# Expert first layer: all hidden chunks computed directly in transposed layout, hidden accumulators spread over four PSUM banks

A Trainium2 kernel in raw Bass, reviewed for correctness before it was run.

## The reference

~~~python
import numpy as np
import jax
import jax.numpy as jnp
def _softmax(x, axis=-1):
    return jax.nn.softmax(x, axis=axis)
def _gelu(x):
    return jax.nn.gelu(x, approximate=True)
def _silu(x):
    return jax.nn.silu(x)
def _sigmoid(x):
    return jax.nn.sigmoid(x)
def _layernorm(x, axis=-1, eps=1e-05):
    m = jnp.mean(x, axis=axis, keepdims=True)
    v = jnp.var(x, axis=axis, keepdims=True)
    return (x - m) / jnp.sqrt(v + eps)
def _scatter_add(tgt, idx, src, axis=0):
    return tgt.at[idx].add(src)
def _segment_sum(src, seg, n):
    return jax.ops.segment_sum(src, seg, n)
kernel_name = 'mk_decoder_preln_d1_seqx_r4_4040d3'
def setup_inputs(seed: int=0):
    np.random.seed(seed)
    _w = jnp.asarray
    def _rec_inputs():
        import jax
        import jax.numpy as jnp
        _rk = jax.random.key(seed)
        x = -0.0002928 + 1 * jax.random.normal(jax.random.fold_in(_rk, 1), (16, 128, 256), jnp.float32)
        _lenS = 128 - jax.random.randint(jax.random.fold_in(_rk, 7), (16,), 0, max(1, 128 // 4) + 1, jnp.int32)
        _lenS2 = 128 - jax.random.randint(jax.random.fold_in(_rk, 8), (16,), 0, max(1, 128 // 4) + 1, jnp.int32)
        _ctx_1024P = jax.random.normal(jax.random.fold_in(_rk, 11), (16, 16, 256), jnp.float32)
        _ctx_1024c = jax.random.dirichlet(jax.random.fold_in(_rk, 511), 0.3 * jnp.ones((16,), jnp.float32), (16, 128))
        _ctx_1024t = jnp.einsum('bsk,bkd->bsd', _ctx_1024c, _ctx_1024P)
        _ctx_1024t = _ctx_1024t * jax.lax.rsqrt(jnp.mean(jnp.square(_ctx_1024t)) + 1e-12) * 0.953939
        ctx_1024 = -1.39393e-06 + 0.999914 * (_ctx_1024t + 0.3 * jax.random.normal(jax.random.fold_in(_rk, 611), (16, 128, 256), jnp.float32))
        return (x, ctx_1024)
    x, ctx_1024 = _rec_inputs()
    def _L0_attn_setup():
        import jax, jax.numpy as jnp
        import numpy as np
        def _rope_cos_sin(m, d, dtype=jnp.float32):
            i = jnp.arange(d // 2, dtype=dtype)
            theta = jnp.power(jnp.asarray(10000.0, dtype), -2.0 * (i - 1.0) / d)
            pos = jnp.arange(m, dtype=dtype)
            ang = pos[:, None] * theta[None, :]
            return (jnp.cos(ang), jnp.sin(ang))
        def _rotate(t, cos, sin):
            te = t[..., 0::2]
            to = t[..., 1::2]
            re = te * cos + to * sin
            ro = -te * sin + to * cos
            return jnp.stack((re, ro), axis=-1).reshape(t.shape)
        key = jax.random.key(seed)
        k1, k2, k3, k4 = jax.random.split(key, 4)
        b, m, d = (4, 512, 256)
        scale = 1.0 / np.sqrt(d)
        return {'x': jax.random.normal(k1, (b, m, d), dtype=jnp.float32), 'w_q': jax.random.normal(k2, (d, d), dtype=jnp.float32) * scale, 'w_k': jax.random.normal(k3, (d, d), dtype=jnp.float32) * scale, 'w_v': jax.random.normal(k4, (d, d), dtype=jnp.float32) * scale}
    _L0_attn_all = _L0_attn_setup()
    _L0_attn_in = {k: v for k, v in _L0_attn_all.items() if k in ('w_q', 'w_k', 'w_v')}
    del _L0_attn_all
    def _L0_xattn_setup():
        import jax, jax.numpy as jnp
        import numpy as np
        B, L, D_MODEL = (2, 512, 256)
        HEADS, DH, K = (8, 128, 64)
        DILATIONS = np.array([1, 1, 2, 2, 4, 4, 8, 8], dtype=np.int32)
        key = jax.random.key(seed)
        ks = jax.random.split(key, 8)
        s_in = 1.0 / np.sqrt(D_MODEL)
        s_c = 1.0 / np.sqrt(HEADS * DH)
        return {'query': jax.random.normal(ks[0], (B, L, D_MODEL), dtype=jnp.float32), 'key': jax.random.normal(ks[1], (B, L, D_MODEL), dtype=jnp.float32), 'value': jax.random.normal(ks[2], (B, L, D_MODEL), dtype=jnp.float32), 'Wq': jax.random.uniform(ks[3], (HEADS, DH, D_MODEL), minval=-s_in, maxval=s_in), 'bq': jnp.zeros((HEADS, DH), dtype=jnp.float32), 'Wk': jax.random.uniform(ks[4], (HEADS, DH, D_MODEL), minval=-s_in, maxval=s_in), 'bk': jnp.zeros((HEADS, DH), dtype=jnp.float32), 'Wv': jax.random.uniform(ks[5], (HEADS, DH, D_MODEL), minval=-s_in, maxval=s_in), 'bv': jnp.zeros((HEADS, DH), dtype=jnp.float32), 'Wc': jax.random.uniform(ks[6], (D_MODEL, HEADS * DH), minval=-s_c, maxval=s_c), 'bc': jnp.zeros((D_MODEL,), dtype=jnp.float32)}
    _L0_xattn_all = _L0_xattn_setup()
    _L0_xattn_in = {k: v for k, v in _L0_xattn_all.items() if k in ('Wq', 'bq', 'Wk', 'bk', 'Wv', 'bv', 'Wc', 'bc')}
    del _L0_xattn_all
    def _L0_ffn_setup():
        import jax, jax.numpy as jnp
        import numpy as np
        B, F, D, H, E, K = (4, 512, 256, 512, 8, 2)
        key = jax.random.key(seed)
        ks = jax.random.split(key, 9)
        sc = lambda k, shape, fan_in: jax.random.normal(k, shape, jnp.float32) * fan_in ** (-0.5)
        return {'x': jax.random.normal(ks[0], (B, F, D), jnp.float32), 'rw1': sc(ks[1], (D, D), D), 'rb1': jnp.zeros((D,), jnp.float32), 'rw2': sc(ks[2], (D, E), D), 'rb2': jnp.zeros((E,), jnp.float32), 'ew1': sc(ks[3], (E, D, H), D), 'eb1': jnp.zeros((E, H), jnp.float32), 'ew2': sc(ks[4], (E, H, D), H), 'eb2': jnp.zeros((E, D), jnp.float32)}
    _L0_ffn_all = _L0_ffn_setup()
    _L0_ffn_in = {k: v for k, v in _L0_ffn_all.items() if k in ('rw1', 'rb1', 'rw2', 'rb2', 'ew1', 'eb1', 'ew2', 'eb2')}
    del _L0_ffn_all
    return {'x': x, 'ctx_1024': ctx_1024, 'L0_attn_w_q': _L0_attn_in['w_q'], 'L0_attn_w_k': _L0_attn_in['w_k'], 'L0_attn_w_v': _L0_attn_in['w_v'], 'L0_xattn_Wq': _L0_xattn_in['Wq'], 'L0_xattn_bq': _L0_xattn_in['bq'], 'L0_xattn_Wk': _L0_xattn_in['Wk'], 'L0_xattn_bk': _L0_xattn_in['bk'], 'L0_xattn_Wv': _L0_xattn_in['Wv'], 'L0_xattn_bv': _L0_xattn_in['bv'], 'L0_xattn_Wc': _L0_xattn_in['Wc'], 'L0_xattn_bc': _L0_xattn_in['bc'], 'L0_ffn_rw1': _L0_ffn_in['rw1'], 'L0_ffn_rb1': _L0_ffn_in['rb1'], 'L0_ffn_rw2': _L0_ffn_in['rw2'], 'L0_ffn_rb2': _L0_ffn_in['rb2'], 'L0_ffn_ew1': _L0_ffn_in['ew1'], 'L0_ffn_eb1': _L0_ffn_in['eb1'], 'L0_ffn_ew2': _L0_ffn_in['ew2'], 'L0_ffn_eb2': _L0_ffn_in['eb2']}
def reference(x, ctx_1024, L0_attn_w_q, L0_attn_w_k, L0_attn_w_v, L0_xattn_Wq, L0_xattn_bq, L0_xattn_Wk, L0_xattn_bk, L0_xattn_Wv, L0_xattn_bv, L0_xattn_Wc, L0_xattn_bc, L0_ffn_rw1, L0_ffn_rb1, L0_ffn_rw2, L0_ffn_rb2, L0_ffn_ew1, L0_ffn_eb1, L0_ffn_ew2, L0_ffn_eb2):
    import jax
    import jax.numpy as jnp
    def _L0_attn_ref(x, w_q, w_k, w_v):
        import jax, jax.numpy as jnp
        import numpy as np
        def _rope_cos_sin(m, d, dtype=jnp.float32):
            i = jnp.arange(d // 2, dtype=dtype)
            theta = jnp.power(jnp.asarray(10000.0, dtype), -2.0 * (i - 1.0) / d)
            pos = jnp.arange(m, dtype=dtype)
            ang = pos[:, None] * theta[None, :]
            return (jnp.cos(ang), jnp.sin(ang))
        def _rotate(t, cos, sin):
            te = t[..., 0::2]
            to = t[..., 1::2]
            re = te * cos + to * sin
            ro = -te * sin + to * cos
            return jnp.stack((re, ro), axis=-1).reshape(t.shape)
        b, m, d = x.shape
        q = jnp.einsum('bmd,ed->bme', x, w_q)
        k = jnp.einsum('bmd,ed->bme', x, w_k)
        v = jnp.einsum('bmd,ed->bme', x, w_v)
        cos, sin = _rope_cos_sin(m, d, x.dtype)
        q_rot = _rotate(q, cos, sin)
        k_rot = _rotate(k, cos, sin)
        scores = jnp.einsum('bqd,bkd->bqk', q_rot, k_rot) / jnp.sqrt(jnp.asarray(d, x.dtype))
        causal = jnp.tril(jnp.ones((m, m), dtype=bool))
        scores = jnp.where(causal[None], scores, jnp.asarray(-jnp.inf, scores.dtype))
        attn = jax.nn.softmax(scores, axis=-1)
        return jnp.einsum('bqk,bkd->bqd', attn, v)
    def _L0_xattn_ref(query, key, value, Wq, bq, Wk, bk, Wv, bv, Wc, bc):
        import jax, jax.numpy as jnp
        import numpy as np
        B, L, D_MODEL = (2, 512, 256)
        HEADS, DH, K = (8, 128, 64)
        DILATIONS = np.array([1, 1, 2, 2, 4, 4, 8, 8], dtype=np.int32)
        Lq = query.shape[-2]
        q = jnp.einsum('bld,hed->bhle', query, Wq) + bq[:, None, :]
        k = jnp.einsum('bld,hed->bhle', key, Wk) + bk[:, None, :]
        v = jnp.einsum('bld,hed->bhle', value, Wv) + bv[:, None, :]
        offsets = jnp.arange(K) - (K - 1) // 2
        dil = jnp.asarray(DILATIONS)
        idx = jnp.arange(Lq)[None, :, None] + offsets[None, None, :] * dil[:, None, None]
        valid = (idx >= 0) & (idx < Lq)
        idxc = jnp.clip(idx, 0, Lq - 1)
        gather = jax.vmap(lambda xh, ih: xh[:, ih], in_axes=(1, 0), out_axes=1)
        k_win = gather(k, idxc)
        v_win = gather(v, idxc)
        scores = jnp.einsum('bhld,bhlkd->bhlk', q, k_win)
        scores = jnp.where(valid[None], scores, jnp.asarray(-1000000000.0, scores.dtype))
        attn = jax.nn.softmax(scores, axis=-1)
        out = jnp.einsum('bhlk,bhlkd->bhld', attn, v_win)
        out = out.transpose(0, 2, 1, 3).reshape(out.shape[0], Lq, HEADS * DH)
        return out @ Wc.T + bc
    def _L0_ffn_ref(x, rw1, rb1, rw2, rb2, ew1, eb1, ew2, eb2):
        import jax, jax.numpy as jnp
        import numpy as np
        B, F, D, H, E, K = (4, 512, 256, 512, 8, 2)
        b, f, d = x.shape
        t = x.reshape(b * f, d)
        logits = jax.nn.silu(t @ rw1 + rb1) @ rw2 + rb2
        vals, idx = jax.lax.top_k(logits, K)
        rows = jnp.arange(t.shape[0])[:, None]
        masked = jnp.full_like(logits, -jnp.inf).at[rows, idx].set(vals)
        w = jax.nn.softmax(masked, axis=1)
        eh = jax.nn.silu(jnp.einsum('td,edh->teh', t, ew1) + eb1[None])
        eo = jnp.einsum('teh,ehd->ted', eh, ew2) + eb2[None]
        y = t + jnp.einsum('te,ted->td', w, eo)
        return y.reshape(b, f, d)
    x = x + _L0_attn_ref(_layernorm(x, axis=-1), L0_attn_w_q, L0_attn_w_k, L0_attn_w_v)
    x = x + _L0_xattn_ref(_layernorm(x, axis=-1), ctx_1024, ctx_1024, L0_xattn_Wq, L0_xattn_bq, L0_xattn_Wk, L0_xattn_bk, L0_xattn_Wv, L0_xattn_bv, L0_xattn_Wc, L0_xattn_bc)
    x = x + _L0_ffn_ref(_layernorm(x, axis=-1), L0_ffn_rw1, L0_ffn_rb1, L0_ffn_rw2, L0_ffn_rb2, L0_ffn_ew1, L0_ffn_eb1, L0_ffn_ew2, L0_ffn_eb2)
    return x
_drawn_inputs = setup_inputs
def setup_inputs(seed=0):
    import zlib
    import numpy as np
    out = dict(_drawn_inputs(seed))
    spreads = {'L0_xattn_bq': (0.0, 0.1),
     'L0_xattn_bk': (0.0, 0.8),
     'L0_xattn_bv': (0.0, 0.1),
     'L0_xattn_bc': (0.0, 0.1),
     'L0_ffn_rb1': (0.0, 0.1),
     'L0_ffn_rb2': (0.0, 0.1),
     'L0_ffn_eb1': (0.0, 0.386),
     'L0_ffn_eb2': (0.0, 0.1)}
    factors = {}
    for name, (base, spread) in spreads.items():
        noise = np.random.default_rng([zlib.crc32(name.encode()), seed]).standard_normal(out[name].shape)
        drawn = base * np.exp(spread * noise) if base else spread * noise
        out[name] = jnp.asarray(drawn.astype(out[name].dtype))
    for name, factor in factors.items():
        out[name] = (out[name] * factor).astype(out[name].dtype)
    return out
~~~

## The kernel before

This version passed the check below.

Parts that the change does not touch are left out, as marked.

~~~python
from contextlib import ExitStack
import numpy as np
import concourse.bass as bass
from concourse import mybir
F32 = mybir.dt.float32
F16 = mybir.dt.float16
BF16 = mybir.dt.bfloat16
U32 = mybir.dt.uint32
I32 = mybir.dt.int32
ALU = mybir.AluOpType
ACT = mybir.ActivationFunctionType
AX = mybir.AxisListType.X
P = 128
B, L, D = 16, 128, 256
GB = 4
G = B // GB
TOK = GB * L
KC = D // P
H, DH = 8, 128
DILATIONS = (1, 1, 2, 2, 4, 4, 8, 8)
WIN = 64
E, HID = 8, 512
MC = HID // P
PARTS = E + E // 2
EPS = 1e-5
NEG = -1e30
UP = 256.0
DOWN = 1.0 / (UP * UP)
MID = 16.0
MID_DOWN = 1.0 / (MID * UP)
ATTN_SCALE = DOWN * DOWN / float(D) ** 0.5
ROW = 2 * D + 2 * E
def bc(ap, shape):
    return ap.to_broadcast(shape)
class Room:
    def __init__(self, ap):
        self.ap, self.at = ap, 0
    def take(self, a, b):
        view = self.ap[:, self.at:self.at + a * b].rearrange("p (a b) -> p a b", a=a)
        self.at += a * b
        assert self.at <= self.ap.shape[1]
        return view
    def cells(self, n, dt=F32):
        words = -(-n * (2 if dt is F16 else 4) // 4)
        view = self.ap[:, self.at:self.at + words]
        self.at += words
        assert self.at <= self.ap.shape[1]
        return view if dt is F32 else view.bitcast(dt)
    def grid(self, a, b, dt=F32):
        return self.cells(a * b, dt).rearrange("p (a b) -> p a b", a=a)
SLOTS = 3
STEPS = 6
LAG = 3
TILES = (B * L * 2 + E * (P - 1)) // P
TRAIL = 2 * LAG + 2
GATES = 8
BANKS = 2
TURNED = 1
OLD = B - GB
CHOOSE, NEW_COUNTS, NEW_LANES = 3, 6, 8
FULL = -(-(OLD * L * 2 - E * (P - 1)) // P)
REST = (B * L * 2 - FULL * P + E * (P - 1)) // P
assert FULL + REST == TILES
WORDS_FULL = -(-FULL // STEPS)
WORDS = WORDS_FULL - (-REST // STEPS)
JO, JN = 2 * OLD, 2 * GB
FAR = 16384
SKIP = 8192
RW = ROW // 2
CONSTS = (("before", P), ("iota_p", P), ("iota_t", TILES), ("steps", B), ("less", E * E), ("token", B), ("iota8", E),
          ("ident", P), ("octal", STEPS))
def column(t):
    return t if t < FULL else t - FULL + WORDS_FULL * STEPS
def decoder(nc, a, out):
    (x, ctxt, w1a, w2a, wca, xbias, bcd, rw1, rb1, rw2, rb2, consts, disp, staged, late) = (
        a[k] for k in ("x", "ctx", "w1", "w2", "wc", "xbias", "bc", "rw1", "rb1", "rw2", "rb2", "consts", "disp", "staged",
                       "late"))
    eb1, eb2, pick_expert = (a[k] for k in ("eb1", "eb2", "pick_expert"))
    rows = nc.dram_tensor("rows", [B * L, ROW // 2], U32, kind="Internal").ap()
    picked = nc.dram_tensor("picked", [2 * B * L, D], F32, kind="Internal").ap()
    base = nc.dram_tensor("resid", [B * L, D], F32, kind="Internal").ap()
    split = nc.dram_tensor("split", [P, PARTS, MC, 2, D], F16, kind="Internal").ap()
    with ExitStack() as ctx:
        def sb(name, shape, dt=F32):
            return ctx.enter_context(nc.sbuf_tensor(name, shape, dt))
        def bank(name):
            return ctx.enter_context(nc.psum_tensor(name, [P, 512], F32))
        def sem(name):
            return ctx.enter_context(nc.semaphore(name))
        eidx, dc, identh = sb("eidx", [P, B, 2]), sb("dc", [P, sum(n for _, n in CONSTS)]), sb("identh", [P, P], F16)
        up_f, up, down = (sb("up_f", [P, E, KC * HID]), sb("up", [P, E, MC, 2, D], F16), sb("down", [P, E, MC, 2, D], F16))
        row = sb("row", [P, GB, ROW], F16)
        ge, gs, g1, g2 = (sb(n, [P, GB]) for n in ("ge", "gs", "g1", "g2"))
        m1, m2 = sb("m1", [P, GB, E]), sb("m2", [P, GB, E])
        room, cols = Room(dc), {}
        for name, n in CONSTS:
            cols[name] = room.cells(n)
        before, iota_p, iota_t, steps, less, token, iota8, ident, octal = (cols[k] for k, _ in CONSTS)
        room = Room(up_f[:].rearrange("p e n -> p (e n)").bitcast(F16))
        w2h, w2l = room.take(KC, 3072), room.take(KC, 3072)
# ... lines 101 to 148 left out
        SPARE = (E - 1, E - 3, E - 2)
# ... lines 150 to 165 left out
        TPA, TPB, PJ, SC, OV, OP = 7, 6, 18, (8, 6), 2, 6
        PROJ = 14
        HALVES = (slice(0, GB // 2), slice(GB // 2, GB))
# ... lines 169 to 212 left out
        (count, full_n, full_first, quota, used, used_s, first_s, open_, off_o, off_n, rest_n, rest_first, last_t, shift_o,
         shift_n, left, left_n) = (room.cells(E) for _ in range(17))
        sooner, sooner_n = room.grid(G, TILES // SLOTS), room.cells(G)
        ends, ends_old = room.cells(G), room.cells(G - 1)
        hot_r = raws[:].bitcast(F16).rearrange("p (j n) -> p j n", n=P)
        room = Room(halved[:].bitcast(F32))
        b1, b2f, b2, b2l = room.cells(E * MC), room.cells(D), room.cells(D, F16), room.cells(D, F16)
        pick = room.cells(E * P, F16)
        hot_t = room.cells((JO + JN) * REST)
        placed = room.cells(2 * B * E)
        room = Room(cst)
        got = [room.cells(RW, U32) for _ in range(SLOTS)]
        room = Room(up_f[:, E // 2:E].rearrange("p e n -> p (e n)"))
        hT = [room.grid(MC, P) for _ in range(BANKS)]
        hTh = [room.grid(MC, P, F16) for _ in range(SLOTS)]
        hTl = [room.grid(MC, P, F16) for _ in range(SLOTS)]
        xt = [room.grid(4, P, F16) for _ in range(SLOTS)]
        room = Room(wch[:].rearrange("p h d -> p (h d)").bitcast(F32))
        ys = [room.cells(D) for _ in range(SLOTS)]
        resid = v2[:].rearrange("p b n -> p (b n)").rearrange("p (b d) -> p b d", b=B)
        z0 = up_f[:, 0:E // 2].rearrange("p e n -> p (e n)").rearrange("p (b d) -> p b d", b=B)
        z1 = outs[:].rearrange("p (b d) -> p b d", b=B)
        beforeh, onesh, iotah = (sb(n, [P, P], F16) for n in ("beforeh", "onesh", "iotah"))
        gate = [sb(f"gate{s}", [P, 1]) for s in range(GATES)]
        pre = [p2[:, k, 0:TURNED].rearrange("p a b -> p (a b)") for k in range(BANKS)]
        src_row, dst_row = sb("src_row", [P, TILES], U32), sb("dst_row", [P, TILES], U32)
        texp_i, packed_i = sb("texp_i", [P, WORDS * STEPS], I32), sb("packed_i", [P, WORDS], I32)
        early_i, euler = sb("early_i", [P, G], I32), sb("euler", [P, GB])
        tp, hb, ht, yb = sc0, (pj0, pj1), (op, sc1), (tpA, tpB)
        USE = OV * G
        RANK_OLD, TABLE_OLD, HIDDEN, LOGITS = USE + 1, USE + 2, (USE + 3, USE + 5), USE + 7
        RANK_NEW, TABLE_NEW = USE + 8, USE + 9
        small_in, b2_hi, b2_lo, b2_lo_in = (sem(n) for n in ("small_in", "b2_hi", "b2_lo", "b2_lo_in"))
        chain, counted, hot_t_done, pay_done, lanes_done = (
            sem(n) for n in ("chain", "counted", "hot_t_done", "pay_done", "lanes_done"))
        idx_done, dst_done, texp_done, packed_done = (sem(n) for n in ("idx_done", "dst_done", "texp_done", "packed_done"))
        gathered = [sem(f"gathered{s}") for s in range(SLOTS)]
        scattered = [sem(f"scattered{s}") for s in range(SLOTS)]
        tp_full, tp_free, gated = sem("tp_full"), sem("tp_free"), sem("gated")
        h_full, h_kept, ht_full, silu_done, h_hi, h_lo = (
            sem(n) for n in ("h_full", "h_kept", "ht_full", "silu_done", "h_hi", "h_lo"))
        y_full, y_free, y_part = sem("y_full"), sem("y_free"), sem("y_part")
        z0_in, z1_in = ([sem(f"z{k}_in{g}") for g in range(G)] for k in range(2))
        early_done, out_done = sem("early_done"), sem("out_done")
        summed, fin_done, resid_in = sem("summed"), sem("fin_done"), sem("resid_in")
        picked_t = picked.rearrange("(k g p b) d -> k g p b d", k=2, b=GB, g=G)
        out_t = out.rearrange("b p d -> (b p) d").rearrange("(g p b) d -> g p b d", b=GB, g=G)
        block = ctx.enter_context(nc.Block())
        @block.sync
        def _(sp):
            sp.sem_inc(row_out, 16)
            sp.dma_start(xg[:], x_t[0]).then_inc(xg_in, 16)
            sp.dma_start(w1f, w1a).then_inc(w1_in, 16)
            sp.dma_start(dc[:], disp).then_inc(const_in, 16)
            sp.dma_start(cg[:], c_t[0]).then_inc(cg_in, 16)
            sp.dma_start(wkf, w2a[:, :, 0:1024]).then_inc(wk_in, 16)
            sp.dma_start(cst[:], consts).then_inc(table_in, 16)
            sp.dma_start(bias[:], xbias).then_inc(table_in, 16)
            sp.dma_start(wvf, w2a[:, :, 1024:2048]).then_inc(wv_in, 16)
# ... lines 272 to 446 left out
        def _(act):
# ... lines 448 to 458 left out
            def turned(g):
                act.wait_ge(tpA_full, TPA * g + 1)
                copy(xTh[:], tpA[:].bitcast(F16)).then_inc(tpA_free, 1)
            def project(g, kind, js):
                for j in js:
# ... lines 464 to 493 left out
            def front(g, r=None, final=False):
# ... lines 495 to 514 left out
                act.wait_ge(tpA_full, TPA * g + 2)
                copy(pT1[:], tpA[:]).then_inc(tpA_free, 1)
                if r is not None:
                    act.wait_ge(sc_full[0], SC[0] * r + 7)
                    copy(rTh[:], sc0[:].bitcast(F16)).then_inc(sc_free[0], 1)
                project(g, 1, range(1))
                if r is not None:
# ... lines 522 to 536 left out
                act.wait_ge(tpA_full, TPA * g + 3)
                copy(xTh[:], tpA[:].bitcast(F16)).then_inc(tpA_free, 1)
                if final:
                    spare_high(1)
# ... lines 541 to 546 left out
            def up_high():
                act.wait_ge(up_in, 16)
                copy(up[:, E // 2, :, 0, :], up_f[:, 0, :].rearrange("p (m d) -> p m d", m=MC), UP).then_inc(up_hi, 1)
            def spare_high(q):
                act.wait_ge(spare_in[q], 16)
                if q == 1:
                    act.wait_ge(pj_full[1], PJ * (G - 1) + 10)
                if q == 2:
                    act.wait_ge(tpB_full, TPB * (G - 1) + 2)
                copy(up[:, SPARE[q], :, 0, :], spare[q].rearrange("p (m d) -> p m d", m=MC), UP).then_inc(spare_hi, 1)
            def back(g, more):
                project(g, 2, range(1, 2))
# ... lines 559 to 561 left out
                for n in range(8 + 4):
                    if n >= 4:
# ... lines 564 to 568 left out
                        copy(oTh[:, (m // 2) % 2, hh:hh + 4, :].rearrange("p a b -> p (a b)"), pj[m % 2][:], MID)\
                            .then_inc(o_hi, 1)
                    if more and n == 8:
                        early(g + 1, 0)
                    if more and n == 11:
                        part_high(g, 0)
                        turned(g + 1)
                    if not more and n == 6:
                        up_high()
                    if not more and n == 8:
                        act.preload_act_table(ACT.Silu)
                    if not more and n == 10:
                        act.wait_ge(small_in, 48)
                        copy(b2, b2f, UP).then_inc(b2_hi, 1)
# ... lines 583 to 588 left out
                    for i in range(4):
                        last = act.activation(p2[:, s, i, :], sc[s][:, i * P:(i + 1) * P], ACT.Exp,
                                              bias=nm2[:, s, i:i + 1], scale=1.0,
                                              accum_out=sum2[:, s, i:i + 1])
                    last.then_inc(sc_free[s], 1)
                    if more and n == 0:
                        early(g + 1, 1)
            act.wait_ge(w1_in, 16)
# ... lines 597 to 609 left out
            back(G - 1, False)
            def last_high(h):
                high(3, G - 1 + h, row[:, HALVES[h], 0:D], HALVES[h])
            def last_turned(h):
                act.wait_ge(tpA_full, TPA * G + h + 1)
                t = slice(h * 2 * P, (h + 1) * 2 * P)
                copy(rTh[:, :, t], tpA[:].bitcast(F16).rearrange("p (c t) -> p c t", c=KC)[:, :, t]).then_inc(tpA_free, 1)
            def last_hidden(h):
                act.wait_ge(ov_full, HIDDEN[h] + KC - 1)
                for m in range(KC):
                    t = slice(h * 2 * P, (h + 1) * 2 * P)
                    act.activation(th[:, m, t], ov[:, m * 2 * P:(m + 1) * 2 * P], ACT.Tanh, bias=rb1half[:, m:m + 1],
                                   scale=0.5 * DOWN).then_inc(last_tanh, 1)
            def take(t):
                act.wait_ge(tp_full, t + 1)
                copy(xt[t % SLOTS][:].rearrange("p (j c) t -> p j c t", j=2),
                     tp[:].bitcast(F16)[:, 0:4 * P].rearrange("p (j t c) -> p j c t", j=2, c=KC)).then_inc(tp_free, 1)
            def silu(t):
                k = t % BANKS
                if t >= BANKS:
                    act.wait_ge(h_lo, t - BANKS + 1)
                if t in (0, FULL):
                    act.wait_ge(texp_done, (0, FULL).index(t) + 1)
                e = act.value_load(texp_i[0:1, bass.ds(column(t), 1)], min_val=0, max_val=E - 1)
                act.wait_ge(ht_full, t + 1)
                for m in range(MC):
                    last = act.activation(hT[k][:, m, :], ht[k][:, m * P:(m + 1) * P], ACT.Silu,
                                          bias=b1[:, bass.ds(e * MC + m, 1)], scale=DOWN)
                last.then_inc(silu_done, 1)
                act.wait_ge(silu_done, t + 1)
                if t >= SLOTS:
                    act.wait_ge(y_full, t - SLOTS + 1)
                act.activation(hTh[t % SLOTS][:], hT[k][:], ACT.Copy, scale=MID).then_inc(h_hi, 1)
            act.wait_ge(row_out, 16 * (G - 1) + 16)
            last_high(0)
            take(0)
            take(1)
            last_turned(0)
            for t in range(TILES + 1):
                if t > 0:
                    silu(t - 1)
                if t == 0:
                    last_high(1)
                if t + 2 < TILES:
                    take(t + 2)
                if t == 0:
# ... lines 656 to 661 left out
            for s in range(SLOTS):
                act.wait_ge(scattered[s], 16 * (TILES // SLOTS))
            act.dma_start(z1[:, (G - 1) * GB:], picked_t[1, G - 1]).then_inc(z1_in[G - 1], 16)
            act.wait_ge(fin_done, G)
            act.dma_start(out_t[G - 1], z0[:, (G - 1) * GB:]).then_inc(out_done, 16)
        @block.vector
        def _(dve):
# ... lines 669 to 706 left out
            def turned(g):
                dve.wait_ge(tpB_full, TPB * g + 1)
                dve.tensor_copy(xTl[:], tpB[:].bitcast(F16)).then_inc(tpB_free, 1)
            def weights_low2(i, src):
                dve.wait_ge(w2_hi, i + 1)
# ... lines 712 to 756 left out
            def router_turned(r, u1):
                dve.wait_ge(sc_full[1], u1 + 1)
                dve.tensor_copy(rTl[:], sc1[:].bitcast(F16)).then_inc(sc_free[1], 1)
            def router(r, u0, u1):
                for m in range(KC):
# ... lines 762 to 767 left out
            def choose(r, bank_, full, free, use):
# ... lines 769 to 786 left out
                dve.wait_ge(ixf_done, r + 1)
                dve.tensor_copy(eidx[:, bass.ds(r * GB, GB), :], ixf[:]).then_inc(kept, 1)
                dve.tensor_tensor(m1[:], iob, ixf[:, :, 0:1].to_broadcast([P, GB, E]), ALU.is_equal)
                dve.tensor_tensor(m2[:], iob, ixf[:, :, 1:2].to_broadcast([P, GB, E]), ALU.is_equal).then_inc(hot, 1)
# ... lines 791 to 805 left out
            def front(g, r=None, final=False):
# ... lines 807 to 830 left out
                dve.wait_ge(sc_full[0], s1)
                dve.tensor_reduce(mx1[:], sc0[:].rearrange("p (b t) -> p b t", b=GB), AX, ALU.max).then_inc(max1, 1)
                dve.wait_ge(max1, g + 1)
                dve.tensor_scalar(nm1[:], mx1[:], -ATTN_SCALE, None, ALU.mult).then_inc(neg1, 1)
# ... lines 835 to 864 left out
                dve.wait_ge(tpB_full, TPB * g + 2)
                dve.tensor_copy(xTl[:], tpB[:].bitcast(F16)).then_inc(tpB_free, 1)
                if r is None:
                    dve.wait_ge(r1_hi, 1)
# ... lines 869 to 871 left out
                    dve.wait_ge(bc_in, 16)
                    dve.tensor_tensor(bcs[:], bcs[:], sc1[:, 0:D], ALU.add).then_inc(bc_done, 1)
                    dve.wait_ge(wc_hi, 1)
                    dve.scalar_tensor_tensor(out=wcl[:], in0=wcf, scalar=UP, in1=wch[:], op0=ALU.mult,
# ... lines 876 to 879 left out
            step = [0]
            def done(ins):
                step[0] += 1
                ins.then_inc(chain, 1)
            def settled():
                dve.wait_ge(chain, step[0])
# ... lines 886 to 907 left out
            def slots_of(hot_k, place, first_j, n):
# ... lines 909 to 913 left out
                done(dve.tensor_reduce(slot[:, first_j:first_j + 2 * n], flat.rearrange("p (j e) -> p j e", e=E), AX, ALU.add))
            def tile_experts(first, tiles, count_, at):
                done(dve.tensor_tensor(last_t, first, tiles, ALU.add))
                settled()
# ... lines 918 to 980 left out
            def old_lanes():
# ... lines 982 to 995 left out
                dve.tensor_tensor(pay[:, 0:JO * FULL].rearrange("p (j t) -> p j t", j=JO), hot_v,
                                  signed[:, c].unsqueeze(2).to_broadcast([P, JO, FULL]), ALU.mult).then_inc(pay_done, 1)
            def sources(use, n, at):
                dve.wait_ge(ov_full, use)
                dve.tensor_copy(inv[:, 0:n], ov[:, 0:n]).then_inc(ov_free, 1)
# ... lines 1001 to 1003 left out
                settled()
                dve.tensor_scalar(src_row[:, at:at + n], mag[:, 0:n], -1.0, 0.0, ALU.add, ALU.max).then_inc(idx_done, 1)
            def targets(n, at):
                dve.tensor_scalar(size[:, 0:n], mag[:, 0:n], -1.0, None, ALU.add)
                dve.tensor_scalar(isneg[:, 0:n], inv[:, 0:n], 0.0, float(B * L), ALU.is_lt, ALU.mult)
# ... lines 1009 to 1011 left out
                settled()
                dve.tensor_tensor(dst_row[:, at:at + n], dsum[:, 0:n], iszero[:, 0:n], ALU.add).then_inc(dst_done, 1)
            def new_counts():
                dve.wait_ge(ov_full, RANK_NEW)
# ... lines 1016 to 1037 left out
            def new_lanes():
# ... lines 1039 to 1048 left out
                dve.tensor_tensor(hot_t.rearrange("p (j t) -> p j t", t=REST),
                                  iotah[:, FULL:TILES].unsqueeze(1).to_broadcast([P, JO + JN, REST]),
                                  tf.unsqueeze(2).to_broadcast([P, JO + JN, REST]), ALU.is_equal).then_inc(hot_t_done, 1)
            def counts_of_ends():
                dve.tensor_copy(ends[:, G - 1:G], place_new[:, 0, E - 1:E])
                done(dve.tensor_scalar(ends[:, 0:G - 1], ends_old, shift_o[:, E - 1:E], -float(FAR), ALU.add, ALU.add))
                settled()
                done(dve.scalar_tensor_tensor(out=sooner, in0=iota_t.rearrange("p (n s) -> p n s", s=SLOTS)[:, :, 0].unsqueeze(1)
                                              .to_broadcast([P, G, TILES // SLOTS]), scalar=float(P),
                                              in1=ends.unsqueeze(2).to_broadcast([P, G, TILES // SLOTS]),
                                              op0=ALU.mult, op1=ALU.is_lt))
                settled()
                done(dve.tensor_reduce(sooner_n, sooner, AX, ALU.add))
                settled()
                dve.tensor_scalar(early_i[:], sooner_n, 16.0, 16.0, ALU.mult, ALU.max).then_inc(early_done, 1)
            def hidden_low(t):
                s = t % SLOTS
                dve.wait_ge(h_hi, t + 1)
                dve.scalar_tensor_tensor(out=hTl[s][:], in0=hT[t % BANKS][:], scalar=MID, in1=hTh[s][:], op0=ALU.mult,
                                         op1=ALU.subtract).then_inc(h_lo, 1)
            def keep_hidden(t):
                dve.wait_ge(h_full, t + 1)
                dve.tensor_copy(pre[t % BANKS], hb[t % BANKS][:, 0:TURNED * P]).then_inc(h_kept, 1)
            def take(t):
                s = t % SLOTS
                if t in (0, FULL):
                    dve.wait_ge(texp_done, (0, FULL).index(t) + 1)
                e = dve.value_load(texp_i[0:1, bass.ds(column(t), 1)], min_val=0, max_val=E - 1)
                dve.wait_ge(gathered[s], 16 * (t // SLOTS + 1))
                if t >= GATES:
                    dve.wait_ge(y_free, t - GATES + 2)
                dve.tensor_scalar(gate[t % GATES][:], got[s].bitcast(F32)[:, bass.ds(e + D, 1)], MID_DOWN, None,
                                  ALU.mult).then_inc(gated, 1)
            def weigh_out(t):
                s = t % SLOTS
                if t >= SLOTS:
                    dve.wait_ge(scattered[s], 16 * (t // SLOTS))
                dve.wait_ge(y_full, t + 1)
                g, y = gate[t % GATES], yb[t % BANKS]
                dve.tensor_scalar(ys[s], y[:, 0:D], g[:], None, ALU.mult).then_inc(y_part, 1)
                dve.wait_ge(y_part, t + 1)
                dve.scalar_tensor_tensor(out=ys[s], in0=y[:, D:2 * D], scalar=g[:], in1=ys[s],
                                         op0=ALU.mult, op1=ALU.add).then_inc(y_free, 1)
            def back(g, more):
# ... lines 1093 to 1098 left out
                def transposed(m):
                    full, free, src = ((tpA_full, tpA_free, tpA), (tpB_full, tpB_free, tpB))[m % 2]
                    dve.wait_ge(full, ((TPA * g + 3), (TPB * g + 2))[m % 2] + m // 2 + 1)
                    if m >= 2:
# ... lines 1103 to 1171 left out
                if not more:
# ... lines 1173 to 1188 left out
                    rows_low_half(0)
                    residual(3, sc1)
                    targets(FULL, 0)
                    dve.wait_ge(b2_hi, 1)
# ... lines 1193 to 1197 left out
            dve.wait_ge(const_in, 16)
            dve.tensor_copy(identh[:], ident).then_inc(ready, 1)
            normed(1, 0, xg)
            dve.wait_ge(w1_hi, 1)
# ... lines 1202 to 1212 left out
            back(G - 2, True)
            front(G - 1, G - 2, final=True)
            back(G - 1, False)
            norm(3, G, x2, HALVES[1])
            dve.sem_inc(y_free, 1)
            last_turned(0)
            take(0)
            take(1)
            normed(3, G, x2, HALVES[1])
            for t in range(TILES + LAG + 1):
                if t >= LAG + 1:
                    weigh_out(t - LAG - 1)
                if t + 2 < TILES:
                    take(t + 2)
                if t == 0:
                    rows_low_half(1)
                if 2 <= t < TILES + 2:
                    hidden_low(t - 2)
                if t < TILES:
                    keep_hidden(t)
                if t == 0:
                    last_hidden(0)
                if t == 1:
                    last_turned(1)
                if t == 2:
                    last_hidden(1)
                if t == CHOOSE:
                    choose(G - 1, ov, ov_full, ov_free, LOGITS - 1)
                if t == CHOOSE + 1:
                    ones_and_signs(slice(OLD, B), hot_new, JO, G)
                if t == CHOOSE + 2:
                    weigh(G - 1)
                if t == NEW_COUNTS:
                    new_counts()
                    new_tiles()
                if t == NEW_COUNTS + 1:
                    new_places()
                if t == NEW_LANES:
# ... lines 1251 to 1277 left out
        def _(pe):
# ... lines 1279 to 1288 left out
            def three(out, whi, wlo, xhi, xlo):
                terms = [(c, w, v) for c in range(KC) for w, v in ((whi, xhi), (whi, xlo), (wlo, xhi))]
                for i, (c, w, v) in enumerate(terms):
                    last = pe.matmul(out, w(c), v(c), start=(i == 0), stop=(i == len(terms) - 1))
                return last
# ... lines 1294 to 1409 left out
            def ranks(bs, use_counted, free):
# ... lines 1411 to 1415 left out
                for b in range(n_all):
                    n = n_all - b
                    ins = pe.matmul(ov[:, (b + 1) * E:(n_all + 1) * E].rearrange("p (n e) -> p n e", n=n), onesh[:],
                                    both[:, bs.start + b:bs.start + b + 1, :].to_broadcast([P, n, E]), start=False, stop=True,
                                    skip_group_check=True)
                ins.then_inc(ov_full, 1)
            def table(entries, tiles, paid, lanes, free):
                pe.wait_ge(ov_free, free)
                pe.wait_ge(pay_done, paid)
                pe.wait_ge(lanes_done, lanes)
                for j in range(entries):
                    ins = pe.matmul(ov[:, 0:tiles], hot_r[:, j, :], pay[:, j * tiles:(j + 1) * tiles],
                                    start=(j == 0), stop=(j == entries - 1))
                ins.then_inc(ov_full, 1)
            def turn(t):
                s = t % SLOTS
# ... lines 1432 to 1434 left out
                for j in range(2):
                    ins = pe.transpose(tp[:, j * P:(j + 1) * P], g[:, j * P:(j + 1) * P], ident)
                ins.then_inc(tp_full, 1)
            def back(g, more):
                pe.wait_ge(tpA_free, TPA * g + 3)
# ... lines 1440 to 1468 left out
                for n in range(8 + 4):
# ... lines 1470 to 1494 left out
                    if n in (6, 8, 10, 11):
# ... lines 1496 to 1506 left out
                        for h in range(H):
                            for k, (o, w) in enumerate(((oTh, wch), (oTl, wch), (oTh, wcl))):
                                last = pe.matmul(dst[:, 0:D], o[:, b % 2, h, :], w[:, h, :],
                                                 start=(h == 0 and k == 0), stop=(h == H - 1 and k == 2))
                            if not more and (b, h) == (1, H // 2 - 1):
                                table(JO, FULL, 1, JO // 8, RANK_OLD)
                        last.then_inc(op_full, 1)
# ... lines 1514 to 1530 left out
            def last_rows(h):
                pe.wait_ge(ln[3]["hi"], G + h)
                pe.wait_ge(tpA_free, TPA * G + h)
                pe.wait_ge(tpB_free, TPB * G + h)
                for dst, at, full in ((tpA, 0, tpA_full), (tpB, D, tpB_full)):
                    if at == D:
                        pe.wait_ge(ln[3]["lo"], G + h)
                    view = dst[:].bitcast(F16)
                    for c in range(KC):
                        for b in range(HALVES[h].start, HALVES[h].stop):
                            last = pe.transpose(view[:, c * TOK + b * P:c * TOK + (b + 1) * P],
                                                row[:, b, at + c * P:at + (c + 1) * P], identh[:])
                    last.then_inc(full, 1)
            def last_hidden(h):
# ... lines 1545 to 1552 left out
            def last_logits():
                pe.wait_ge(last_hid, KC * 2)
                pe.wait_ge(ov_free, LOGITS - 1)
                for b in range(GB):
                    for m in range(KC):
                        last = pe.matmul(ov[:, b * E:(b + 1) * E], xb[:, m, b * P:(b + 1) * P], rw2s[:, m, :],
                                         start=(m == 0), stop=(m == KC - 1))
                last.then_inc(ov_full, 1)
            LOAD_AT = 4
            down_rows = down[:].rearrange("p e m k d -> p (e m k d)")
            next_turn = ctx.enter_context(pe.register("next_turn"))
            def load(i):
                pe.reg_load(next_turn, packed_i[0:1, i:i + 1])
            def experts():
                w = pe.snap(next_turn, min_val=0, max_val=E ** STEPS - 1)
                return [(w >> (3 * k)) & (E - 1) for k in range(STEPS)]
            up_rows = up[:].rearrange("p e m k d -> p (e m k d)")
            def first_layer(t, e):
                b = hb[t % BANKS]
                if t < 1 or t == TILES - 1:
                    pe.wait_ge(tp_free, t + 1)
                for c in range(KC):
                    for i, (w, x) in enumerate(((0, c), (0, KC + c), (1, c))):
                        at = e * (2 * MC * D) + (2 * c * 2 + w) * D
                        ins = pe.matmul(b[:, 0:TURNED * P], xt[t % SLOTS][:, x, :], up_rows[:, bass.ds(at, TURNED * P)],
                                        start=(c == 0 and i == 0), stop=(c == KC - 1 and i == 2))
                ins.then_inc(h_full, 1)
                if t >= BANKS:
                    pe.wait_ge(silu_done, t - BANKS + 1)
                for m in range(TURNED, MC):
                    for c in range(KC):
                        for i, (w, x) in enumerate(((0, c), (0, KC + c), (1, c))):
                            at = e * (2 * MC * D) + ((c * HID + m * P) // D * 2 + w) * D + m * P % D
                            pe.matmul(ht[t % BANKS][:, m * P:(m + 1) * P], up_rows[:, bass.ds(at, P)],
                                      xt[t % SLOTS][:, x, :], start=(c == 0 and i == 0), stop=(c == KC - 1 and i == 2))
            def turn_hidden(t):
                k = t % BANKS
                pe.wait_ge(h_kept, t + 1)
                for m in range(TURNED):
                    ins = pe.transpose(ht[k][:, m * P:(m + 1) * P], pre[k][:, m * P:(m + 1) * P], ident)
                ins.then_inc(ht_full, 1)
            def second_layer(t, e):
                q, y = t % SLOTS, yb[t % BANKS]
                pe.wait_ge(h_lo, t + 1)
                for m in range(MC):
                    at = e * (2 * MC * D) + m * 2 * D
                    pe.matmul(y[:], hTh[q][:, m, :], down_rows[:, bass.ds(at, 2 * D)],
                              start=(m == 0), stop=False, skip_group_check=True)
                    pe.matmul(y[:, 0:D], hTl[q][:, m, :], down_rows[:, bass.ds(at, D)],
                              start=False, stop=False, skip_group_check=True)
                pe.matmul(y[:, 0:D], pick[:, bass.ds(e * P, P)], b2, start=False, stop=True,
                          skip_group_check=True).then_inc(y_full, 1)
            pe.wait_ge(sc_free[0], SC[0] * (G - 1) + 5)
            turn(0)
            turn(1)
            pe.wait_ge(packed_done, 1)
            load(0)
            before, own = None, experts()
            last_rows(0)
            pe.wait_ge(up_lo, 1)
            pe.wait_ge(spare_lo, 3)
            pe.wait_ge(split_up_in, 16)
            for t in range(TILES + LAG):
                k = column(t) % STEPS
                if k == 0 and 0 < t < TILES:
                    before, own = own, experts()
                if t == 0:
                    pe.wait_ge(op_free, OP * G - 1)
                if t == 1:
                    pe.wait_ge(op_free, OP * G)
                    pe.wait_ge(sc_free[1], SC[1] * (G - 1) + 4)
                if t < TILES:
                    first_layer(t, own[k])
                if 1 <= t <= TILES:
                    turn_hidden(t - 1)
                if t == LAG:
                    pe.wait_ge(split_in, 64)
                    pe.wait_ge(b2_lo_in, 16)
                if t >= LAG:
                    old = column(t - LAG) % STEPS
                    same = t >= TILES or column(t) // STEPS == column(t - LAG) // STEPS
                    second_layer(t - LAG, (own if same else before)[old])
                if k == LOAD_AT and column(t) // STEPS + 1 < WORDS and t < TILES:
                    if column(t) // STEPS + 1 == WORDS_FULL:
                        pe.wait_ge(packed_done, 2)
                    load(column(t) // STEPS + 1)
                if t + 2 < TILES:
                    turn(t + 2)
                if t == 0:
                    last_hidden(0)
                if t == 1:
                    last_rows(1)
                if t == 2:
# ... lines 1646 to 1652 left out
def extra_data(np, n, data):
    f = np.float32
    p = np.arange(P)
    row = lambda v: np.tile(np.asarray(v, f), (P, 1))
    up_w = n["L0_ffn_ew1"].reshape(E, P, KC, HID).transpose(1, 0, 2, 3).reshape(P, E, KC * HID)
    down_w = n["L0_ffn_ew2"].reshape(E, MC, P, D).transpose(2, 0, 1, 3).reshape(P, E, MC * D)
    data["staged"] = np.concatenate([down_w, up_w[:, 0:E // 2]], axis=1).reshape(P, PARTS, MC, D)
    data["late"] = up_w[:, E // 2:E]
    data["eb1"] = n["L0_ffn_eb1"].reshape(E, MC, P).transpose(2, 0, 1).reshape(P, E * MC)
    data["pick_expert"] = np.repeat(np.tile(16.0 * np.eye(E), (2, 1)), P, axis=1).astype(np.float16)
    data["pick_expert"] = np.concatenate([data["pick_expert"], np.zeros((P - 2 * E, E * P), np.float16)])
    data["eb2"] = np.concatenate([n["L0_ffn_eb2"], np.zeros((P - E, D), n["L0_ffn_eb2"].dtype)])
    data["disp"] = np.concatenate([
        (p[:, None] < p[None, :]).astype(f), row(p), row(np.arange(TILES)), row(P * np.arange(B)),
        row((np.arange(E)[None, :] < np.arange(E)[:, None]).reshape(-1)),
        (P * np.arange(B)[None, :] + p[:, None] + 1).astype(f), row(np.arange(E)), np.eye(P, dtype=f),
# ... lines 1669 to 1684 left out
def kernel(**inputs):
# ... lines 1686 to 1709 left out
    for name, a in data.items():
        arrays["in_" + name] = np.ascontiguousarray(a)
        aps[name] = nc.dram_tensor("in_" + name, a.shape, mybir.dt.from_np(a.dtype), kind="ExternalInput").ap()
    out = nc.dram_tensor("out", [B, L, D], F32, kind="ExternalOutput").ap()
# ... lines 1714 to 1717 left out
~~~

## The change

Previously the first 128-wide hidden chunk of each expert tile was computed token-major in `pj0`/`pj1`, copied to SBUF by the Vector engine and transposed back on the Tensor engine. The change computes all `MC` chunks hidden-major with the same matmul form, so the copy, the transpose, the `pre` buffers and the `h_full`/`h_kept` semaphores go away. The two freed banks join `op` and `sc1`, making `ht` a ring of four. The Tensor engine can then run up to three tiles ahead of the SiLU, with less Vector work per tile.

~~~diff
--- before.py
+++ after.py
@@ -54,9 +54,8 @@
 TILES = (B * L * 2 + E * (P - 1)) // P
 TRAIL = 2 * LAG + 2
 GATES = 8
 BANKS = 2
-TURNED = 1
 OLD = B - GB
 CHOOSE, NEW_COUNTS, NEW_LANES = 3, 6, 8
 FULL = -(-(OLD * L * 2 - E * (P - 1)) // P)
 REST = (B * L * 2 - FULL * P + E * (P - 1)) // P
@@ -233,13 +232,12 @@
         z0 = up_f[:, 0:E // 2].rearrange("p e n -> p (e n)").rearrange("p (b d) -> p b d", b=B)
         z1 = outs[:].rearrange("p (b d) -> p b d", b=B)
         beforeh, onesh, iotah = (sb(n, [P, P], F16) for n in ("beforeh", "onesh", "iotah"))
         gate = [sb(f"gate{s}", [P, 1]) for s in range(GATES)]
-        pre = [p2[:, k, 0:TURNED].rearrange("p a b -> p (a b)") for k in range(BANKS)]
         src_row, dst_row = sb("src_row", [P, TILES], U32), sb("dst_row", [P, TILES], U32)
         texp_i, packed_i = sb("texp_i", [P, WORDS * STEPS], I32), sb("packed_i", [P, WORDS], I32)
         early_i, euler = sb("early_i", [P, G], I32), sb("euler", [P, GB])
-        tp, hb, ht, yb = sc0, (pj0, pj1), (op, sc1), (tpA, tpB)
+        tp, ht, yb = sc0, (op, sc1, pj0, pj1), (tpA, tpB)
         USE = OV * G
         RANK_OLD, TABLE_OLD, HIDDEN, LOGITS = USE + 1, USE + 2, (USE + 3, USE + 5), USE + 7
         RANK_NEW, TABLE_NEW = USE + 8, USE + 9
         small_in, b2_hi, b2_lo, b2_lo_in = (sem(n) for n in ("small_in", "b2_hi", "b2_lo", "b2_lo_in"))
@@ -248,10 +246,10 @@
         idx_done, dst_done, texp_done, packed_done = (sem(n) for n in ("idx_done", "dst_done", "texp_done", "packed_done"))
         gathered = [sem(f"gathered{s}") for s in range(SLOTS)]
         scattered = [sem(f"scattered{s}") for s in range(SLOTS)]
         tp_full, tp_free, gated = sem("tp_full"), sem("tp_free"), sem("gated")
-        h_full, h_kept, ht_full, silu_done, h_hi, h_lo = (
-            sem(n) for n in ("h_full", "h_kept", "ht_full", "silu_done", "h_hi", "h_lo"))
+        ht_full, silu_done, h_hi, h_lo = (
+            sem(n) for n in ("ht_full", "silu_done", "h_hi", "h_lo"))
         y_full, y_free, y_part = sem("y_full"), sem("y_free"), sem("y_part")
         z0_in, z1_in = ([sem(f"z{k}_in{g}") for g in range(G)] for k in range(2))
         early_done, out_done = sem("early_done"), sem("out_done")
         summed, fin_done, resid_in = sem("summed"), sem("fin_done"), sem("resid_in")
@@ -624,17 +622,17 @@
                 act.wait_ge(tp_full, t + 1)
                 copy(xt[t % SLOTS][:].rearrange("p (j c) t -> p j c t", j=2),
                      tp[:].bitcast(F16)[:, 0:4 * P].rearrange("p (j t c) -> p j c t", j=2, c=KC)).then_inc(tp_free, 1)
             def silu(t):
-                k = t % BANKS
+                k, h = t % BANKS, ht[t % len(ht)]
                 if t >= BANKS:
                     act.wait_ge(h_lo, t - BANKS + 1)
                 if t in (0, FULL):
                     act.wait_ge(texp_done, (0, FULL).index(t) + 1)
                 e = act.value_load(texp_i[0:1, bass.ds(column(t), 1)], min_val=0, max_val=E - 1)
                 act.wait_ge(ht_full, t + 1)
                 for m in range(MC):
-                    last = act.activation(hT[k][:, m, :], ht[k][:, m * P:(m + 1) * P], ACT.Silu,
+                    last = act.activation(hT[k][:, m, :], h[:, m * P:(m + 1) * P], ACT.Silu,
                                           bias=b1[:, bass.ds(e * MC + m, 1)], scale=DOWN)
                 last.then_inc(silu_done, 1)
                 act.wait_ge(silu_done, t + 1)
                 if t >= SLOTS:
@@ -1065,11 +1063,8 @@
                 s = t % SLOTS
                 dve.wait_ge(h_hi, t + 1)
                 dve.scalar_tensor_tensor(out=hTl[s][:], in0=hT[t % BANKS][:], scalar=MID, in1=hTh[s][:], op0=ALU.mult,
                                          op1=ALU.subtract).then_inc(h_lo, 1)
-            def keep_hidden(t):
-                dve.wait_ge(h_full, t + 1)
-                dve.tensor_copy(pre[t % BANKS], hb[t % BANKS][:, 0:TURNED * P]).then_inc(h_kept, 1)
             def take(t):
                 s = t % SLOTS
                 if t in (0, FULL):
                     dve.wait_ge(texp_done, (0, FULL).index(t) + 1)
@@ -1227,10 +1222,8 @@
                 if t == 0:
                     rows_low_half(1)
                 if 2 <= t < TILES + 2:
                     hidden_low(t - 2)
-                if t < TILES:
-                    keep_hidden(t)
                 if t == 0:
                     last_hidden(0)
                 if t == 1:
                     last_turned(1)
@@ -1567,30 +1560,19 @@
                 w = pe.snap(next_turn, min_val=0, max_val=E ** STEPS - 1)
                 return [(w >> (3 * k)) & (E - 1) for k in range(STEPS)]
             up_rows = up[:].rearrange("p e m k d -> p (e m k d)")
             def first_layer(t, e):
-                b = hb[t % BANKS]
+                h = ht[t % len(ht)]
                 if t < 1 or t == TILES - 1:
                     pe.wait_ge(tp_free, t + 1)
-                for c in range(KC):
-                    for i, (w, x) in enumerate(((0, c), (0, KC + c), (1, c))):
-                        at = e * (2 * MC * D) + (2 * c * 2 + w) * D
-                        ins = pe.matmul(b[:, 0:TURNED * P], xt[t % SLOTS][:, x, :], up_rows[:, bass.ds(at, TURNED * P)],
-                                        start=(c == 0 and i == 0), stop=(c == KC - 1 and i == 2))
-                ins.then_inc(h_full, 1)
-                if t >= BANKS:
-                    pe.wait_ge(silu_done, t - BANKS + 1)
-                for m in range(TURNED, MC):
+                if t >= len(ht):
+                    pe.wait_ge(silu_done, t - len(ht) + 1)
+                for m in range(MC):
                     for c in range(KC):
                         for i, (w, x) in enumerate(((0, c), (0, KC + c), (1, c))):
                             at = e * (2 * MC * D) + ((c * HID + m * P) // D * 2 + w) * D + m * P % D
-                            pe.matmul(ht[t % BANKS][:, m * P:(m + 1) * P], up_rows[:, bass.ds(at, P)],
-                                      xt[t % SLOTS][:, x, :], start=(c == 0 and i == 0), stop=(c == KC - 1 and i == 2))
-            def turn_hidden(t):
-                k = t % BANKS
-                pe.wait_ge(h_kept, t + 1)
-                for m in range(TURNED):
-                    ins = pe.transpose(ht[k][:, m * P:(m + 1) * P], pre[k][:, m * P:(m + 1) * P], ident)
+                            ins = pe.matmul(h[:, m * P:(m + 1) * P], up_rows[:, bass.ds(at, P)],
+                                            xt[t % SLOTS][:, x, :], start=(c == 0 and i == 0), stop=(c == KC - 1 and i == 2))
                 ins.then_inc(ht_full, 1)
             def second_layer(t, e):
                 q, y = t % SLOTS, yb[t % BANKS]
                 pe.wait_ge(h_lo, t + 1)
@@ -1622,10 +1604,8 @@
                     pe.wait_ge(op_free, OP * G)
                     pe.wait_ge(sc_free[1], SC[1] * (G - 1) + 4)
                 if t < TILES:
                     first_layer(t, own[k])
-                if 1 <= t <= TILES:
-                    turn_hidden(t - 1)
                 if t == LAG:
                     pe.wait_ge(split_in, 64)
                     pe.wait_ge(b2_lo_in, 16)
                 if t >= LAG:
~~~

## The check

The check is the build for the chip, then a run in the instruction-level simulator with its race detector on. The run must end, and the outputs must be finite and agree with the reference within bounds. The ways it can end:

A. it passes
B. a data race: two accesses to the same memory (SBUF, PSUM or DRAM) that nothing orders, a PSUM bank conflict among them
C. a semaphore race: a wait that different increments can meet, or an increment or clear that is not ordered with a wait and can change what the wait sees
D. deadlock or hang: instructions wait on each other for ever, whether the build finds the cycle, the simulator stops, or the run times out
E. NaN or inf turns up in an output or on the way
F. wrong values: finite, but they differ from the reference by more than the check allows
G. a read of memory that was never written or still holds another tile's data, or an access out of bounds
H. the build refuses the kernel: no space, an operand or instruction that the hardware rules do not allow, or a check of the builder such as low-precision accumulation
I. the chip stops the program with an error

## The review, before the run

The main risk is lost ordering. Two PE waits on other engines are gone or weaker: `h_kept` is removed, and `silu_done >= t-1` becomes `silu_done >= t-3`. `ht_full` also fires earlier. Each buffer that might have leaned on these is traced below.

**`ht` ring.** `first_layer(t)` writes `ht[t % 4]` after `pe.wait_ge(silu_done, t - len(ht) + 1)`, so `silu(t-4)` has read that bank. ACT reads it after `ht_full >= t+1`, incremented by the last matmul of the tile. PE and ACT therefore never share a bank.

**First use of the banks.** `op` at t=0 and `sc1` at t=1 keep their `op_free` and `sc_free[1]` waits. `pj0` and `pj1` move from t=0 and t=1 to t=2 and t=3, later in the same PE stream, so whatever protected them still does.

**`xt`, three slots.** ACT trip t+1 runs `silu(t)` and then `take(t+3)`, which overwrites `xt[t%3]`. `silu(t)` waits for the final matmul of `first_layer(t)`, the last reader. For the read side, `turn(t+1)` at PE trip t-1 must already wait for `take(t)`, because `tp` is one bank. The last tile has no such turn and keeps its explicit `tp_free` wait.

**`yb` = `tpA`/`tpB`.** `second_layer(t)` has no `y_free` wait. It waits `h_lo >= t+1`, from `hidden_low(t)` at DVE trip t+2. That trip starts with `weigh_out(t+2-4) = weigh_out(t-2)`, the previous reader of the bank. The removed `h_kept` wait was only a second proof.

**`tpA` at the handover; least trust.** `second_layer(0)` at PE trip 3 overwrites `tpA`, which ACT reads in `last_turned(1)`. Formerly `silu_done >= 2` at trip 3 placed PE after ACT trip 1; now trip 3 has no `silu_done` wait. `h_lo >= 1` reaches only `silu(0)`, early in ACT trip 1. What remains is the router step around PE trip 2, `last_hidden(1)`, whose body is not shown. It consumes `rTh`, and the only semaphore that copy raises is `tpA_free`. At h=0 the same function ran before any `h_kept` or `silu_done` wait, so its wait must be explicit. For `tpB`, DVE `last_turned(1)` at trip 1 precedes `hidden_low(0)` at trip 2.

**`hT`, `hTh`, `hTl`.** `silu(t)` waits `h_lo >= t-1` before reusing `hT`, and `y_full >= t-2` before reusing `hTh`. `hidden_low(t)` follows `weigh_out(t-2)`, which waits `y_full >= t-1`, so `second_layer(t-3)` has finished with `hTl`. The overlay on `w2l` is safe because `hT` is written only after PE has passed its projections.

**`got`, `gate`, `ys`.** The removed waits never reached far enough to cover a three-slot gather. Those guards (`gated`, `tp_free`, `y_free`, `scattered`) must be explicit already and are untouched.

**Counts.** `ht_full` gets one increment per tile, 39 in all, against `silu` waits 1 to 39. `silu_done` has one producer. No mixed increments appear.

**Deadlock.** No wait is raised. The cycle PE `first_layer(t)`, ACT trip t+1, DVE trip t+2, PE `second_layer(t)` at trip t+3 closes. `silu(t)` needs `second_layer(t-3)` at PE trip t, after `first_layer(t)`, with nothing circular.

**Indices and layout.** For m=0 the offset `((c*HID)//D*2 + w)*D` equals the old `(2*c*2 + w)*D`. Weights are stationary and `xt` is moving, so the output is hidden by tokens, as the per-partition `b1` bias requires. Chunks m≥1 already used this form.

**PSUM flags.** The four groups in a bank run one after another. Per the Trainium skill's PSUM page, a starting matmul clears written bits, not data, so finished chunks survive.

**Build.** The shown code has no leftover `hb`, `pre`, `TURNED`, `h_full` or `h_kept`. The set of dynamic offsets per tile is the same size.

**Numerics.** The same three-term products and the same `DOWN` scale are used.

Chances: A 0.89, B 0.06, C 0.01, D 0.01, E 0.005, F 0.01, G 0.005, H 0.01, I 0.00.

Forecast: A.

## The result

The version passed the check. It also gave the right result on a Trainium2 chip.

## Why

**The `ht` ring.** `ht` now holds `op, sc1, pj0, pj1`, and both sides index it alike: `h = ht[t % len(ht)]` in `first_layer`, and `k, h = t % BANKS, ht[t % len(ht)]` in `silu`. The hand-over to ACT is `ins.then_inc(ht_full, 1)` on the last matmul of the tile, met by `act.wait_ge(ht_full, t + 1)`. The Trainium skill's page "TensorE: Matmul & The Clock Gate" says matmuls complete in program order, so that increment covers all 24 of them. Over 39 tiles there are 39 increments.

The hand-back is `pe.wait_ge(silu_done, t - len(ht) + 1)`. Tile 4 returns to `op` and waits for 1, which is `silu(0)`. A second wait gives the same bound. Trip t-1 runs `second_layer(t-4)`, whose `pe.wait_ge(h_lo, t + 1)` asks for `h_lo >= t-3` there. `hidden_low(t-4)` raises it after `silu(t-4)` has read the bank. Four banks equal LAG + 1, so the explicit wait adds nothing for t >= 4.

A slip here would be to leave `silu` on `ht[t % BANKS]`: tile 2 would be computed into `pj0` and read from `op` (not run). Moving `then_inc` inside the `m` loop would give four increments per tile and release ACT early (not run).

**`tpA` and `tpB` as `yb`.** `second_layer(t)` has no wait on `y_free`. It needs `h_lo >= t+1`, raised in DVE trip t+2, where `weigh_out(t-2)`, the last reader of that bank, comes first. The removed `keep_hidden(t+2)` stood later in the same DVE trip, so it ordered nothing more for this pair.

**`tpA` at the start of the loop.** `second_layer(0)`, in PE trip 3, overwrites the bank that ACT copies in `last_turned(1)`. The old code also waited for `silu_done >= 2` in that trip, and that wait is gone. The bank must now be protected by PE's wait for that copy, which raises only `tpA_free`, before the router matmuls read `rTh`. The clean race detector agrees with this. The exact wait cannot be quoted, so it remains a deduction.

**`xt`, three slots.** `take(t+3)` overwrites the slot of tile t. On ACT it follows `silu(t)`, which has waited for the final matmul of `first_layer(t)`. Raising `ht_full` earlier is safe because that matmul is the last reader of `xt`.

**`hT`, `hTh`, `hTl`.** `hT` keeps two slots, held by `act.wait_ge(h_lo, t - BANKS + 1)`. `hTh` is held by `act.wait_ge(y_full, t - SLOTS + 1)`. `hidden_low(t)` follows `weigh_out(t-2)`, which has seen `y_full >= t-1`, so `second_layer(t-3)` is finished with `hTl`. Here `k = t % BANKS` had to stay 2 while the PSUM ring grew to 4.

**Numbers.** For m = 0, `((c * HID + m * P) // D * 2 + w) * D + m * P % D` becomes `(2 * c * 2 + w) * D`, the old offset. The weights are stationary and `xt` moves, so the result is hidden by tokens, as the per-partition bias `b1` needs. The other three chunks already used this form. The four groups of a bank run one after another, so a later start clears written bits of finished chunks and leaves their data.

**Deadlock.** No threshold rises. `silu(t)` needs `second_layer(t-3)`, which PE runs in trip t after `first_layer(t)`; the one wait inside that `second_layer` is for `h_lo` of tile t-3, and trip LAG adds the waits for `split_in` and `b2_lo_in`.

**Not settled.** No timing is given, so neither a gain in speed nor how far PE runs ahead is known.

## On a chip

A simulator pass is not a run under the chip's own timing, in which two engines that nothing orders could meet in one PSUM bank: the Trainium skill's page "PSUM — Partial Sum Buffer" says the hardware does not arbitrate such a collision and that readers can get wrong data even without an error near the edge of the overlap. Here the chip gave the right result, in agreement with the semaphore ordering in the code; the number of chip runs is not stated.

## The review in hindsight

The forecast was right. The deciding step was to treat the change as a loss of ordering and to list every buffer that the removed waits might have covered without anyone intending it: "Two PE waits on other engines are gone or weaker". The passage on `yb` settled a case that has no `y_free` wait of its own from printed lines, by placing `weigh_out(t-2)` before `hidden_low(t)` in one DVE trip and calling the removed wait "only a second proof".

The place named as least trusted was well chosen. The review reasoned that the old `silu_done >= 2` had ordered the `tpA` hand-over and that `h_lo >= 1` does not, which holds if ACT runs `last_turned(1)` in its trip 1, in lines that are left out. It then argued from `last_hidden(0)`, which ran before any of the removed waits, that the wait on `tpA_free` must be explicit. That argument is sound for h = 0; for h = 1 it rests on a function body and loop lines that are left out.

One step could have gone further. The ring was closed by its own `silu_done` wait alone; the `h_lo` wait of the previous trip already gives the same bound for t >= 4, because the ring has LAG + 1 banks.

## What to carry to other kernels

When a stage between engines is removed, list every wait that goes with it and ask of each shared buffer, not only the stage's own, what else orders its writer after its last reader. Count that in loop trips, since program order on a third engine may already carry the order. When one ring grows, check that writer, reader and wait use the new length, and that the rings beside it which keep the old length still have their own index. Look hardest at the first trips, where a bank passes from earlier work to the loop and the steady-state argument does not yet hold.
